# First version of a hand-synchronised LSTM-with-residual kernel: split-fp16 weights, ring-buffered input projection, two-half recurrence, blockwise output

A Trainium2 kernel in raw Bass, reviewed for correctness before it was run.

## The reference

~~~python
import numpy as np
import jax
import jax.numpy as jnp
def _softmax(x, axis=-1):
    return jax.nn.softmax(x, axis=axis)
def _gelu(x):
    return jax.nn.gelu(x, approximate=True)
def _silu(x):
    return jax.nn.silu(x)
def _sigmoid(x):
    return jax.nn.sigmoid(x)
def _layernorm(x, axis=-1, eps=1e-05):
    m = jnp.mean(x, axis=axis, keepdims=True)
    v = jnp.var(x, axis=axis, keepdims=True)
    return (x - m) / jnp.sqrt(v + eps)
def _scatter_add(tgt, idx, src, axis=0):
    return tgt.at[idx].add(src)
def _segment_sum(src, seg, n):
    return jax.ops.segment_sum(src, seg, n)
kernel_name = 'mk_cond_resid_d1_seqx_r2_7e819d'
def setup_inputs(seed: int=0):
    np.random.seed(seed)
    _w = jnp.asarray
    def _rec_inputs():
        import jax
        import jax.numpy as jnp
        _rk = jax.random.key(seed)
        x = -0.000125 + 0.9999 * jax.random.normal(jax.random.fold_in(_rk, 1), (8, 512, 512), jnp.float32)
        _lenS = 512 - jax.random.randint(jax.random.fold_in(_rk, 7), (8,), 0, max(1, 512 // 4) + 1, jnp.int32)
        _lenS2 = 512 - jax.random.randint(jax.random.fold_in(_rk, 8), (8,), 0, max(1, 512 // 4) + 1, jnp.int32)
        cond_1024 = -0.00493535 + 1.00056 * jax.random.normal(jax.random.fold_in(_rk, 11), (8, 512), jnp.float32)
        return (x, cond_1024)
    x, cond_1024 = _rec_inputs()
    def _L0_cond_setup():
        import jax, jax.numpy as jnp
        import numpy as np
        import math
        N, T, D, H = (64, 256, 512, 512)
        def lstm_forward(x, h0, Wx, Wh, b):
            Hd = h0.shape[1]
            xW = jnp.einsum('ntd,dg->ntg', x, Wx) + b
            c0 = jnp.zeros_like(h0)
            def step(carry, xw_t):
                prev_h, prev_c = carry
                a = xw_t + prev_h @ Wh
                i = jax.nn.sigmoid(a[:, :Hd])
                f = jax.nn.sigmoid(a[:, Hd:2 * Hd])
                o = jax.nn.sigmoid(a[:, 2 * Hd:3 * Hd])
                g = jnp.tanh(a[:, 3 * Hd:])
                next_c = f * prev_c + i * g
                next_h = o * jnp.tanh(next_c)
                return ((next_h, next_c), next_h)
            (_, _), hs = jax.lax.scan(step, (h0, c0), jnp.swapaxes(xW, 0, 1))
            return jnp.swapaxes(hs, 0, 1)
        key = jax.random.key(seed)
        k1, k2, k3, k4 = jax.random.split(key, 4)
        x = jax.random.normal(k1, (N, T, D), dtype=jnp.float32)
        h0 = jax.random.normal(k2, (N, H), dtype=jnp.float32)
        Wx = jax.random.normal(k3, (D, 4 * H), dtype=jnp.float32) / math.sqrt(D)
        Wh = jax.random.normal(k4, (H, 4 * H), dtype=jnp.float32) / math.sqrt(H)
        b = jnp.zeros((4 * H,), dtype=jnp.float32)
        return {'x': x, 'h0': h0, 'Wx': Wx, 'Wh': Wh, 'b': b}
    _L0_cond_all = _L0_cond_setup()
    _L0_cond_in = {k: v for k, v in _L0_cond_all.items() if k in ('Wx', 'Wh', 'b')}
    del _L0_cond_all
    return {'x': x, 'cond_1024': cond_1024, 'L0_cond_Wx': _L0_cond_in['Wx'], 'L0_cond_Wh': _L0_cond_in['Wh'], 'L0_cond_b': _L0_cond_in['b']}
def reference(x, cond_1024, L0_cond_Wx, L0_cond_Wh, L0_cond_b):
    import jax
    import jax.numpy as jnp
    def _L0_cond_ref(x, h0, Wx, Wh, b):
        import jax, jax.numpy as jnp
        import numpy as np
        import math
        N, T, D, H = (64, 256, 512, 512)
        def lstm_forward(x, h0, Wx, Wh, b):
            Hd = h0.shape[1]
            xW = jnp.einsum('ntd,dg->ntg', x, Wx) + b
            c0 = jnp.zeros_like(h0)
            def step(carry, xw_t):
                prev_h, prev_c = carry
                a = xw_t + prev_h @ Wh
                i = jax.nn.sigmoid(a[:, :Hd])
                f = jax.nn.sigmoid(a[:, Hd:2 * Hd])
                o = jax.nn.sigmoid(a[:, 2 * Hd:3 * Hd])
                g = jnp.tanh(a[:, 3 * Hd:])
                next_c = f * prev_c + i * g
                next_h = o * jnp.tanh(next_c)
                return ((next_h, next_c), next_h)
            (_, _), hs = jax.lax.scan(step, (h0, c0), jnp.swapaxes(xW, 0, 1))
            return jnp.swapaxes(hs, 0, 1)
        return lstm_forward(x, h0, Wx, Wh, b)
    x = x + _L0_cond_ref(x, cond_1024, L0_cond_Wx, L0_cond_Wh, L0_cond_b)
    return x
_drawn_inputs = setup_inputs
def setup_inputs(seed=0):
    import zlib
    import numpy as np
    out = dict(_drawn_inputs(seed))
    spreads = {'L0_cond_b': (0.0, 0.1)}
    factors = {}
    for name, (base, spread) in spreads.items():
        noise = np.random.default_rng([zlib.crc32(name.encode()), seed]).standard_normal(out[name].shape)
        drawn = base * np.exp(spread * noise) if base else spread * noise
        out[name] = jnp.asarray(drawn.astype(out[name].dtype))
    for name, factor in factors.items():
        out[name] = (out[name] * factor).astype(out[name].dtype)
    return out
~~~

## The kernel

A first version; none has passed the check yet.

The kernel runs a 512-step LSTM over 8 sequences and adds the input to every hidden state. Weights, inputs and hidden states are scaled by powers of two and split into high and low fp16 parts, so that fp16 matmuls reach near-fp32 accuracy. The input projection is computed a chunk ahead into a ring and seeded into PSUM by ScalarE, and the recurrent matmuls accumulate onto it. The hidden dimension is worked in two halves so that engines overlap. Blocks of 16 steps are transposed, added to x and stored while later steps run.

~~~python
import concourse.bass as bass
from concourse import mybir
from contextlib import ExitStack
def lstm_residual_kernel(nc, x, h0, wx, wh, b, out):
    fp32, fp16, i32 = mybir.dt.float32, mybir.dt.float16, mybir.dt.int32
    ALU = mybir.AluOpType
    ACT = mybir.ActivationFunctionType
    AX = mybir.AxisListType
    ds = bass.ds
    P = 128
    N, T, D = x.shape
    H = wh.shape[0]
    K = H // P
    GATES = 4
    TILES = GATES * H // P
    HALF_TILES = TILES // 2
    SL = K // 2
    ST = P // N
    BLOCKS = T // ST
    CHUNK_BLOCKS = 4
    CT = CHUNK_BLOCKS * ST
    CW = CT * N
    UNROLL = K
    GROUPS = ST // UNROLL
    RING = 2 * CT
    XRING = 16
    XT_RING = 2 * CHUNK_BLOCKS
    HRING = 4
    AHEAD = 2 * CHUNK_BLOCKS + 1
    FIRST_TILES = TILES + 1
    HB = SL * N
    assert K == 4 and D == H and ST * N == P and CW == 512 and XRING * 2 == BLOCKS
    H_EXP, TOP_EXP, LEAST = 14, 14, 2.0 ** -60
    ONE_EXPONENT = 1 << 23
    BIAS = 127
    WH, WX, X, H0 = range(4)
    def w_columns(half, g0, g1):
        return lambda w: w.rearrange("p k (g v c) -> p k g v c", g=GATES, v=2)[:, :, g0:g1, half, :]
    ctx = ExitStack()
    with ctx:
        def sb(name, shape, dt):
            return ctx.enter_context(nc.sbuf_tensor(name, shape, dt))
        def pb(name, shape, dt):
            return ctx.enter_context(nc.psum_tensor(name, shape, dt))
        def sem(name):
            return ctx.enter_context(nc.semaphore(name))
        wh_hi = sb("wh_hi", [P, K, TILES * P], fp16)
        wh_lo = sb("wh_lo", [P, K, TILES * P], fp16)
        wx_hi = sb("wx_hi", [P, K, TILES * P], fp16)
        wx_lo = sb("wx_lo", [P, K, TILES * P], fp16)
        proj = sb("proj", [P, RING, TILES, N], fp32)
        flat_proj = proj[:, :, :, :].rearrange("p t n b -> p (t n b)")
        wx_raw = flat_proj[:, 0:K * TILES * P].rearrange("p (k n) -> p k n", k=K)
        wh_raw = flat_proj[:, K * TILES * P:2 * K * TILES * P].rearrange("p (k n) -> p k n", k=K)
        x_rows = sb("x_rows", [P, XRING, D], fp32)
        x_stage = sb("x_stage", [P, D], fp32)
        xt_hi = sb("xt_hi", [P, K, XT_RING * P], fp16)
        xt_lo = sb("xt_lo", [P, K, XT_RING * P], fp16)
        h_hist = sb("h_hist", [P, HRING, K, P], fp32)
        h_stage = sb("h_stage", [P, K, P], fp32)
        out_rows = sb("out_rows", [P, 2, D], fp32)
        h_parts = [sb(f"h_parts{i}", [P, K, 2, N], fp16) for i in range(2)]
        gates = [sb(f"gates{v}", [P, (GATES + 1) * HB], fp32) for v in "ab"]
        summed = [sb(f"summed{v}", [P, GATES * HB], fp32) for v in "ab"]
        products = [sb(f"products{v}", [P, 2 * HB], fp32) for v in "ab"]
        o_scaled = [sb(f"o_scaled{v}", [P, HB], fp32) for v in "ab"]
        tanh_c = [sb(f"tanh_c{v}", [P, HB], fp32) for v in "ab"]
        ident = sb("ident", [P, P], fp32)
        ones = sb("ones", [GATES, P], fp32)
        b_rows = sb("b_rows", [TILES, P], fp32)
        b_scaled = sb("b_scaled", [P, TILES], fp32)
        h0_rows = sb("h0_rows", [N, H], fp32)
        h0_parts = sb("h0_parts", [P, K, 2, N], fp16)
        h0_sum = sb("h0_sum", [P, TILES, N], fp32)
        most = sb("most", [P, 4], fp32)
        most_x2 = sb("most_x2", [P, 2], fp32)
        top = sb("top", [4, 1], fp32)
        top_diag = sb("top_diag", [4, 4], fp32)
        power = sb("power", [P, 4], fp32)
        scale = sb("scale", [P, 4], fp32)
        half_scale = sb("half_scale", [P, 4], fp32)
        unit = sb("unit", [P, 1], fp32)
        bias_unit = sb("bias_unit", [P, 1], fp32)
        bias_unit_half = sb("bias_unit_half", [P, 1], fp32)
        proj_tmp = sb("proj_tmp", [P, 2], fp32)
        proj_unit = sb("proj_unit", [P, 1], fp32)
        h0_unit = sb("h0_unit", [P, 1], fp32)
        rec = [[pb(f"rec{v}{i}", [P, 512], fp32) for v in "ab"] for i in range(2)]
        p_proj = pb("p_proj", [P, CW], fp32)
        p_xt = pb("p_xt", [P, K * P], fp32)
        p_out = pb("p_out", [P, K * P], fp32)
        p_set = pb("p_set", [P, 512], fp32)
        BANK_USED = HALF_TILES * 2 * N
        def rec_tile(par, half, n):
            return rec[par][half][:, n * 2 * N:(n + 1) * 2 * N]
        s_wx_in = sem("wx_in")
        s_wh_in = sem("wh_in")
        s_small_in = sem("small_in")
        s_x_late = sem("x_late")
        s_x_in = sem("x_in")
        s_consts = sem("consts")
        s_small_t = sem("small_t")
        s_x_late_max = sem("x_late_max")
        s_most = sem("most_done")
        s_dve = sem("dve_setup")
        s_most_t = sem("most_t")
        s_top = sem("top_ready")
        s_power = sem("power_psum")
        s_scales = sem("scales_ready")
        s_wx_hi = sem("wx_hi_ready")
        s_wh_hi = sem("wh_hi_ready")
        s_wx_split = sem("wx_split")
        s_wh_split = sem("wh_split")
        s_h0_split = sem("h0_split")
        s_h0_prod = sem("h0_prod")
        s_h0_added = sem("h0_added")
        s_bank_set = sem("bank_bits_set")
        s_x_staged = sem("x_staged")
        s_xt_psum = sem("xt_psum")
        s_xt_hi = sem("xt_hi_ready")
        s_xt = sem("xt_ready")
        s_proj_psum = sem("proj_psum")
        s_proj = sem("proj_ready")
        s_seeded = sem("seeded")
        s_rec = [sem("rec_a"), sem("rec_b")]
        s_h = [sem("h_a"), sem("h_b")]
        s_summed = sem("summed_ready")
        s_gates = sem("gates_ready")
        s_products = sem("products_ready")
        s_cell = sem("cell_ready")
        s_o_scaled = sem("o_scaled_ready")
        s_tanh_c = sem("tanh_c_ready")
        s_h_made = sem("h_made")
        s_h_staged = sem("h_staged")
        s_out_psum = sem("out_psum")
        s_out_rows = sem("out_rows_ready")
        s_stored = sem("stored")
        PROJ, XT, OUT = 1, 2, 4
        xt_end = BLOCKS - AHEAD
        proj_end = BLOCKS - CHUNK_BLOCKS
        SEGMENTS = [(0, 1, PROJ | XT), (1, xt_end, PROJ | XT | OUT),
                    (xt_end, proj_end, PROJ | OUT), (proj_end, BLOCKS, OUT)]
        block = ctx.enter_context(nc.Block())
        @block.sync
        def _(sp):
            sp.dma_start(wx_raw, wx.rearrange("(k p) n -> p k n", p=P)).then_inc(s_wx_in, 16)
            sp.dma_start(b_rows[:, :], b.rearrange("(n c) -> n c", c=P)).then_inc(s_small_in, 16)
            sp.dma_start(h0_rows[:, :], h0).then_inc(s_small_in, 16)
            sp.dma_start(wh_raw, wh.rearrange("(k p) n -> p k n", p=P)).then_inc(s_wh_in, 16)
            for late in (1, 0):
                if not late:
                    sp.wait_ge(s_x_late_max, 1)
                for n in range(N):
                    half = x[n, late * XRING * ST:(late + 1) * XRING * ST, :]
                    d = sp.dma_start(x_rows[n * ST:(n + 1) * ST, :, :], half.rearrange("(s t) d -> t s d", t=ST))
                    d.then_inc(s_x_late, 16) if late else d.then_inc(s_x_in, 16 * 6)
            def store(blk):
                sp.wait_ge(s_out_rows, blk + 1)
                for n in range(N):
                    sp.dma_start(out[n, ds(blk * ST, ST), :],
                                 out_rows[n * ST:(n + 1) * ST, ds(blk % 2, 1), :].rearrange("p s d -> p (s d)")
                                 ).then_inc(s_stored, 16)
            with sp.Fori(0, XRING) as blk:
                store(blk)
                for n in range(N):
                    sp.dma_start(x_rows[n * ST:(n + 1) * ST, ds(blk % XRING, 1), :].rearrange("p s d -> p (s d)"),
                                 x[n, ds((blk + XRING) * ST, ST), :]).then_inc(s_x_in, 16)
            with sp.Fori(XRING, BLOCKS) as blk:
                store(blk)
            sp.wait_ge(s_stored, 16 * N * BLOCKS)
        @block.gpsimd
        def _(pool):
            nc.gpsimd.memset(ident[:, :], 0.0).then_inc(s_consts, 1)
            pool.wait_ge(s_consts, 1)
            nc.gpsimd.affine_select(out=ident[:, :], in_=ident[:, :], compare_op=ALU.not_equal, fill=1.0,
                                    base=0, pattern=[[-1, P]], channel_multiplier=1).then_inc(s_consts, 1)
            nc.gpsimd.memset(ones[:, :], 1.0).then_inc(s_consts, 1)
            def stage_x(blk, staged):
                nc.gpsimd.tensor_copy(x_stage[:, :], x_rows[:, ds(blk % XRING, 1), :].rearrange("p s d -> p (s d)")
                                      ).then_inc(s_x_staged, 1)
            pool.wait_ge(s_x_in, 16 * N * 6)
            with pool.Fori(0, AHEAD) as blk:
                pool.wait_ge(s_xt_psum, blk)
                stage_x(blk, blk)
            for first, end, parts in SEGMENTS:
                if not parts & (XT | OUT):
                    continue
                with pool.Fori(first, end) as blk:
                    if parts & XT:
                        pool.wait_ge(s_xt_psum, blk + AHEAD)
                        if first:
                            pool.wait_ge(s_x_in, 16 * N * blk)
                        stage_x(blk + AHEAD, blk + AHEAD)
                    if parts & OUT:
                        pool.wait_ge(s_h[0], blk * ST + 1)
                        pool.wait_ge(s_h[1], blk * ST + 1)
                        pool.wait_ge(s_out_psum, blk - 1)
                        nc.gpsimd.tensor_copy(h_stage[:, :, :].rearrange("p k c -> p (k c)"),
                                              h_hist[:, ds((blk + HRING - 1) % HRING, 1), :, :].rearrange("p s k c -> p (s k c)")
                                              ).then_inc(s_h_staged, 1)
            pool.wait_ge(s_h[0], T + 1)
            pool.wait_ge(s_h[1], T + 1)
            pool.wait_ge(s_out_psum, BLOCKS - 1)
            nc.gpsimd.tensor_copy(h_stage[:, :, :].rearrange("p k c -> p (k c)"),
                                  h_hist[:, (BLOCKS - 1) % HRING, :, :].rearrange("p k c -> p (k c)")
                                  ).then_inc(s_h_staged, 1)
        @block.tensor
        def _(pe):
            def transpose_x(count):
                pe.wait_ge(s_x_staged, count + 1)
                pe.wait_ge(s_xt, count)
                for k in range(K):
                    t = nc.tensor.transpose(p_xt[:, k * P:(k + 1) * P], x_stage[:, k * P:(k + 1) * P], ident[:, :])
                t.then_inc(s_xt_psum, 1)
            def transpose_h(count):
                pe.wait_ge(s_h_staged, count + 1)
                pe.wait_ge(s_out_rows, count)
                for k in range(K):
                    t = nc.tensor.transpose(p_out[:, k * P:(k + 1) * P], h_stage[:, k, :], ident[:, :])
                t.then_inc(s_out_psum, 1)
            def project(tile, k):
                if k == 0:
                    pe.wait_ge(s_proj, tile)
                w_col = ds((tile % TILES) * P, P)
                x_col = ds(((tile // TILES) % 2) * CW, CW)
                for i, (w, xt) in enumerate(((wx_hi, xt_hi), (wx_hi, xt_lo), (wx_lo, xt_hi))):
                    m = nc.tensor.matmul(p_proj[:, :], w[:, k, w_col], xt[:, k, x_col],
                                         start=(k == 0 and i == 0), stop=(k == K - 1 and i == 2))
                if k == K - 1:
                    m.then_inc(s_proj_psum, 1)
            def recur(par, half, tiles, ks, parts):
                for n in tiles:
                    for k in ks:
                        for w in (wh_hi, wh_lo):
                            m = nc.tensor.matmul(rec_tile(par, half, n),
                                                 w[:, k, (half * HALF_TILES + n) * P:(half * HALF_TILES + n + 1) * P],
                                                 parts[:, k, :, :].rearrange("p s b -> p (s b)"),
                                                 start=False, stop=True, skip_group_check=True)
                return m
            pe.wait_ge(s_consts, 3)
            pe.wait_ge(s_small_in, 32)
            nc.tensor.transpose(p_set[:, 0:TILES], b_rows[:, :], ident[0:TILES, 0:TILES])
            for k in range(K):
                t = nc.tensor.transpose(p_set[:, TILES + k * N:TILES + (k + 1) * N],
                                        h0_rows[:, k * P:(k + 1) * P], ident[0:N, 0:N])
            t.then_inc(s_small_t, 1)
            for par in range(2):
                for half in range(2):
                    m = nc.tensor.matmul(rec[par][half][:, 0:BANK_USED], ident[:, :], ident[:, 0:BANK_USED],
                                         start=True, stop=True)
            m.then_inc(s_bank_set, 1)
            pe.wait_ge(s_most, 1)
            nc.tensor.transpose(p_out[0:4, 0:P], most[:, :], ident[:, :]).then_inc(s_most_t, 1)
            pe.wait_ge(s_top, 1)
            nc.tensor.matmul(p_out[:, P:P + 4], ones[:, :], top_diag[:, :], start=True, stop=True).then_inc(s_power, 1)
            with pe.Fori(0, AHEAD) as blk:
                transpose_x(blk)
            pe.wait_ge(s_wx_split, 1)
            pe.wait_ge(s_xt, AHEAD)
            with pe.Fori(0, FIRST_TILES) as tile:
                for k in range(K):
                    project(tile, k)
            pe.wait_ge(s_wh_split, 1)
            pe.wait_ge(s_h0_split, 1)
            for n in range(TILES):
                for k in range(K):
                    for i, w in enumerate((wh_hi, wh_lo)):
                        m = nc.tensor.matmul(p_set[:, n * 2 * N:(n + 1) * 2 * N], w[:, k, n * P:(n + 1) * P],
                                             h0_parts[:, k, :, :].rearrange("p s b -> p (s b)"),
                                             start=(k == 0 and i == 0), stop=(k == K - 1 and i == 1))
            m.then_inc(s_h0_prod, 1)
            low, high = range(0, K // 2), range(K // 2, K)
            every, first_b, last_b = range(HALF_TILES), range(HALF_TILES // 2), range(HALF_TILES // 2, HALF_TILES)
            for first, end, parts in SEGMENTS:
                with pe.Fori(first, end) as blk:
                    with pe.Fori(0, GROUPS) as group:
                        step0 = pe.snap(blk * ST + group * UNROLL)
                        for u in range(UNROLL):
                            par, h_in = u % 2, h_parts[(u + 1) % 2]
                            pe.wait_ge(s_seeded, step0 + u + 1)
                            pe.wait_ge(s_h[0], step0 + u + 1)
                            recur(par, 0, every, low, h_in)
                            recur(par, 1, first_b, low, h_in)
                            pe.wait_ge(s_h[1], step0 + u + 1)
                            recur(par, 0, every, high, h_in).then_inc(s_rec[0], 1)
                            recur(par, 1, last_b, low, h_in)
                            recur(par, 1, every, high, h_in).then_inc(s_rec[1], 1)
                            if parts & PROJ:
                                if u == 0 and parts & XT:
                                    pe.wait_ge(s_xt, ((blk * GROUPS + group + FIRST_TILES) // TILES + 1) * CHUNK_BLOCKS)
                                if u == 0 and not parts & XT:
                                    pe.wait_ge(s_xt, BLOCKS)
                                project(blk * GROUPS + group + FIRST_TILES, u)
                    if parts & XT:
                        transpose_x(blk + AHEAD)
                    if parts & OUT:
                        transpose_h(blk - 1)
            transpose_h(BLOCKS - 1)
        @block.scalar
        def _(act):
            def split_high(raw, hi, name_sem):
                for half in range(2):
                    for g0, g1, by in ((0, 3, half_scale), (3, 4, scale)):
                        yield (raw, hi, half, g0, g1, by)
            def high_parts(raw, hi, which, done):
                for half in range(2):
                    tiles = hi[:, :, half * HALF_TILES * P:(half + 1) * HALF_TILES * P].rearrange("p k (g c) -> p k g c", g=GATES)
                    for g0, g1, by in ((0, 3, half_scale), (3, 4, scale)):
                        for k in range(K):
                            a = nc.scalar.activation(tiles[:, k, g0:g1, :], w_columns(half, g0, g1)(raw)[:, k, :, :],
                                                     ACT.Copy, scale=by[:, which:which + 1])
                a.then_inc(done, 1)
            def x_high(count):
                act.wait_ge(s_xt_psum, count + 1)
                nc.scalar.activation(xt_hi[:, :, ds((count % XT_RING) * P, P)],
                                     p_xt[:, :].rearrange("p (k c) -> p k c", k=K),
                                     ACT.Copy, scale=scale[:, X:X + 1]).then_inc(s_xt_hi, 1)
            def keep_projection(tile):
                act.wait_ge(s_proj_psum, tile + 1)
                to = proj[:, ds(((tile // TILES) % 2) * CT, CT), ds(tile % TILES, 1), :]
                nc.scalar.activation(to.rearrange("p (q t) n b -> p q t (n b)", t=ST),
                                     p_proj[:, :].rearrange("p (q b t) -> p q t b", b=N, t=ST),
                                     ACT.Identity, scale=proj_unit[:, 0:1],
                                     bias=b_scaled[:, ds(tile % TILES, 1)]).then_inc(s_proj, 1)
            def seed(step, par):
                for half in range(2):
                    a = nc.scalar.activation(
                        rec[par][half][:, 0:BANK_USED].rearrange("p (n s b) -> p n s b", s=2, b=N),
                        proj[:, ds(step % RING, 1), half * HALF_TILES:(half + 1) * HALF_TILES, :].rearrange("p t n b -> p (t n) b")
                        .unsqueeze(2).broadcast_to([P, HALF_TILES, 2, N]),
                        ACT.Copy)
                a.then_inc(s_seeded, 1)
            act.wait_ge(s_scales, 1)
            act.wait_ge(s_wx_in, 16)
            high_parts(wx_raw, wx_hi, WX, s_wx_hi)
            act.wait_ge(s_wh_in, 16)
            high_parts(wh_raw, wh_hi, WH, s_wh_hi)
            with act.Fori(0, AHEAD) as blk:
                x_high(blk)
            act.wait_ge(s_wx_split, 1)
            act.wait_ge(s_wh_split, 1)
            with act.Fori(0, FIRST_TILES) as tile:
                keep_projection(tile)
            act.wait_ge(s_bank_set, 1)
            act.wait_ge(s_h0_added, 1)
            seed(0, 0)
            for first, end, parts in SEGMENTS:
                with act.Fori(first, end) as blk:
                    with act.Fori(0, GROUPS) as group:
                        step0 = act.snap(blk * ST + group * UNROLL)
                        for u in range(UNROLL):
                            if u == UNROLL - 1 and parts & PROJ:
                                act.wait_ge(s_proj, ((step0 + UNROLL) // CT + 1) * TILES)
                            seed(step0 + u + 1, (u + 1) % 2)
                            for half in range(2):
                                turn = step0 * 2 + (2 * u + half + 1)
                                act.wait_ge(s_summed, turn)
                                nc.scalar.activation(gates[half][:, 0:GATES * HB], summed[half][:, :], ACT.Tanh,
                                                     scale=unit[:, 0:1]).then_inc(s_gates, 1)
                                act.wait_ge(s_cell, turn)
                                nc.scalar.activation(tanh_c[half][:, :], gates[half][:, GATES * HB:], ACT.Tanh,
                                                     scale=0.5).then_inc(s_tanh_c, 1)
                        if parts & PROJ:
                            keep_projection(blk * GROUPS + group + FIRST_TILES)
                    if parts & XT:
                        x_high(blk + AHEAD)
        @block.vector
        def _(dve):
            chained = [0]
            def chain(instruction):
                chained[0] += 1
                instruction.then_inc(s_dve, 1)
                dve.wait_ge(s_dve, chained[0])
            def low_parts(raw, hi, lo, which, high_done, done):
                dve.wait_ge(high_done, 1)
                for half in range(2):
                    cut = [w[:, :, half * HALF_TILES * P:(half + 1) * HALF_TILES * P].rearrange("p k (g c) -> p k g c", g=GATES)
                           for w in (hi, lo)]
                    for g0, g1, by in ((0, 3, half_scale), (3, 4, scale)):
                        for k in range(K):
                            i = nc.vector.scalar_tensor_tensor(cut[1][:, k, g0:g1, :], w_columns(half, g0, g1)(raw)[:, k, :, :],
                                                               by[:, which:which + 1], cut[0][:, k, g0:g1, :],
                                                               ALU.mult, ALU.subtract)
                i.then_inc(done, 1)
            def x_low(count):
                dve.wait_ge(s_xt_hi, count + 1)
                nc.vector.scalar_tensor_tensor(xt_lo[:, :, ds((count % XT_RING) * P, P)],
                                               p_xt[:, :].rearrange("p (k c) -> p k c", k=K), scale[:, X:X + 1],
                                               xt_hi[:, :, ds((count % XT_RING) * P, P)],
                                               ALU.mult, ALU.subtract).then_inc(s_xt, 1)
            def add_x(blk):
                dve.wait_ge(s_out_psum, blk + 1)
                nc.vector.scalar_tensor_tensor(out_rows[:, ds(blk % 2, 1), :].rearrange("p s d -> p (s d)"), p_out[:, :],
                                               2.0 ** -H_EXP, x_rows[:, ds(blk % XRING, 1), :].rearrange("p s d -> p (s d)"),
                                               ALU.mult, ALU.add).then_inc(s_out_rows, 1)
            for half in range(2):
                nc.vector.memset(gates[half][:, GATES * HB:], 0.0)
            for half in range(2):
                nc.vector.memset(h_parts[1][:, half * SL:(half + 1) * SL, :, :], 0.0).then_inc(s_h[half], 1)
            def most_of(to, of, axis):
                return nc.vector.tensor_reduce(to, of, axis=axis, op=ALU.max, apply_absolute_value=True)
            dve.wait_ge(s_wx_in, 16)
            most_of(most[:, WX:WX + 1], wx_raw, AX.XY)
            dve.wait_ge(s_wh_in, 16)
            most_of(most[:, WH:WH + 1], wh_raw, AX.XY)
            dve.wait_ge(s_small_t, 1)
            most_of(most[:, H0:H0 + 1], p_set[:, TILES:TILES + K * N], AX.X)
            dve.wait_ge(s_x_late, 16 * N)
            most_of(most_x2[:, 1:2], x_rows[:, :, :], AX.XY).then_inc(s_x_late_max, 1)
            dve.wait_ge(s_x_in, 16 * N * 6)
            chain(most_of(most_x2[:, 0:1], x_rows[:, :, :], AX.XY))
            dve.wait_ge(s_x_late_max, 1)
            nc.vector.tensor_reduce(most[:, X:X + 1], most_x2[:, :], axis=AX.X, op=ALU.max).then_inc(s_most, 1)
            dve.wait_ge(s_most_t, 1)
            chain(nc.vector.tensor_reduce(top[:, :], p_out[0:4, 0:P], axis=AX.X, op=ALU.max))
            chain(nc.vector.tensor_scalar(top[:, :], top[:, :], LEAST, None, ALU.max))
            chain(nc.vector.tensor_scalar(top[:, :].bitcast(i32), top[:, :].bitcast(i32), (255 << 23), None, ALU.bitwise_and))
            nc.vector.tensor_scalar(top_diag[:, :], ident[0:4, 0:4], top[:, 0:1], None, ALU.mult).then_inc(s_top, 1)
            dve.wait_ge(s_power, 1)
            chain(nc.vector.tensor_copy(power[:, :], p_out[:, P:P + 4]))
            chain(nc.vector.tensor_scalar(scale[:, :].bitcast(i32), power[:, :].bitcast(i32), -1.0,
                                          float((2 * BIAS + TOP_EXP) * ONE_EXPONENT), ALU.mult, ALU.add))
            nc.vector.tensor_scalar(half_scale[:, :], scale[:, :], 0.5, None, ALU.mult)
            nc.vector.tensor_scalar(unit[:, :], power[:, WH:WH + 1], 2.0 ** -(TOP_EXP + H_EXP), None, ALU.mult)
            chain(nc.vector.tensor_scalar(bias_unit[:, :], scale[:, WH:WH + 1], 2.0 ** (H_EXP - 1), None, ALU.mult))
            nc.vector.tensor_scalar(bias_unit_half[:, :], bias_unit[:, :], 0.5, None, ALU.mult)
            nc.vector.tensor_scalar(h0_unit[:, :], power[:, H0:H0 + 1], 2.0 ** (H_EXP - 1 - TOP_EXP), None, ALU.mult)
            chain(nc.vector.tensor_scalar(proj_tmp[:, 0:1], bias_unit[:, :], 2.0 ** (-2 * TOP_EXP), None, ALU.mult))
            chain(nc.vector.tensor_tensor(proj_tmp[:, 1:2], proj_tmp[:, 0:1], power[:, X:X + 1], ALU.mult))
            chain(nc.vector.tensor_tensor(proj_unit[:, :], proj_tmp[:, 1:2], power[:, WX:WX + 1], ALU.mult))
            for half in range(2):
                b_t = p_set[:, 0:TILES].rearrange("p (g v s) -> p g v s", g=GATES, v=2)[:, :, half, :]
                to = b_scaled[:, half * HALF_TILES:(half + 1) * HALF_TILES].rearrange("p (g s) -> p g s", g=GATES)
                nc.vector.tensor_scalar(to[:, 0:3, :], b_t[:, 0:3, :], bias_unit_half[:, 0:1], None, ALU.mult)
                nc.vector.tensor_scalar(to[:, 3:4, :], b_t[:, 3:4, :], bias_unit[:, 0:1], None, ALU.mult)
            h0_t = p_set[:, TILES:TILES + K * N].rearrange("p (k b) -> p k b", k=K)
            chain(nc.vector.tensor_scalar(h0_parts[:, :, 0, :], h0_t, scale[:, H0:H0 + 1], None, ALU.mult))
            nc.vector.scalar_tensor_tensor(h0_parts[:, :, 1, :], h0_t, scale[:, H0:H0 + 1], h0_parts[:, :, 0, :],
                                           ALU.mult, ALU.subtract).then_inc(s_h0_split, 1)
            nc.vector.tensor_copy(proj_tmp[:, 0:1], proj_tmp[:, 1:2]).then_inc(s_scales, 1)
            low_parts(wx_raw, wx_hi, wx_lo, WX, s_wx_hi, s_wx_split)
            low_parts(wh_raw, wh_hi, wh_lo, WH, s_wh_hi, s_wh_split)
            with dve.Fori(0, AHEAD) as blk:
                x_low(blk)
            dve.wait_ge(s_h0_prod, 1)
            chain(nc.vector.tensor_reduce(h0_sum[:, :, :], p_set[:, 0:TILES * 2 * N].rearrange("p (n s b) -> p n b s", s=2, b=N),
                                          axis=AX.X, op=ALU.add))
            dve.wait_ge(s_proj, FIRST_TILES)
            nc.vector.scalar_tensor_tensor(proj[:, 0, :, :], h0_sum[:, :, :], h0_unit[:, 0:1], proj[:, 0, :, :],
                                           ALU.mult, ALU.add).then_inc(s_h0_added, 1)
            for first, end, parts in SEGMENTS:
                with dve.Fori(first, end) as blk:
                    with dve.Fori(0, GROUPS) as group:
                        step0 = dve.snap(blk * ST + group * UNROLL)
                        for u in range(UNROLL):
                            for half in range(2):
                                turn = step0 * 2 + (2 * u + half + 1)
                                s0 = half * SL
                                gate = gates[half]
                                h_out = h_parts[u % 2]
                                dve.wait_ge(s_rec[half], step0 + u + 1)
                                nc.vector.tensor_reduce(summed[half][:, :].rearrange("p (n b) -> p n b", b=N),
                                                        rec[u % 2][half][:, 0:BANK_USED].rearrange("p (n s b) -> p n b s", s=2, b=N),
                                                        axis=AX.X, op=ALU.add).then_inc(s_summed, 1)
                                dve.wait_ge(s_gates, turn)
                                nc.vector.scalar_tensor_tensor(products[half][:, :], gate[:, 0:2 * HB], 1.0, gate[:, 3 * HB:5 * HB],
                                                               ALU.add, ALU.mult).then_inc(s_products, 1)
                                dve.wait_ge(s_products, turn)
                                nc.vector.scalar_tensor_tensor(gate[:, 4 * HB:5 * HB], products[half][:, HB:2 * HB], 0.5,
                                                               products[half][:, 0:HB], ALU.mult, ALU.add).then_inc(s_cell, 1)
                                nc.vector.tensor_scalar(o_scaled[half][:, :], gate[:, 2 * HB:3 * HB], 1.0, 2.0 ** (H_EXP - 1),
                                                        ALU.add, ALU.mult).then_inc(s_o_scaled, 1)
                                dve.wait_ge(s_o_scaled, turn)
                                dve.wait_ge(s_tanh_c, turn)
                                o3 = o_scaled[half][:, :].rearrange("p (s b) -> p s b", s=SL)
                                tc3 = tanh_c[half][:, :].rearrange("p (s b) -> p s b", s=SL)
                                hist = h_hist[:, ds(blk % HRING, 1), s0:s0 + SL, :].rearrange("p r s (b t) -> p (r s) b t", t=ST)
                                hist = hist[:, :, :, ds(group * UNROLL + u, 1)].rearrange("p s b t -> p s (b t)")
                                nc.vector.tensor_tensor(hist, o3, tc3, ALU.mult).then_inc(s_h_made, 1)
                                nc.vector.tensor_tensor(h_out[:, s0:s0 + SL, 0, :], o3, tc3, ALU.mult).then_inc(s_h_made, 1)
                                dve.wait_ge(s_h_made, turn * 2)
                                nc.vector.tensor_tensor(h_out[:, s0:s0 + SL, 1, :], hist, h_out[:, s0:s0 + SL, 0, :],
                                                        ALU.subtract).then_inc(s_h[half], 1)
                    if parts & XT:
                        x_low(blk + AHEAD)
                    if parts & OUT:
                        if first > 1:
                            dve.wait_ge(s_stored, 16 * N * (blk - 2))
                        add_x(blk - 1)
            dve.wait_ge(s_stored, 16 * N * (BLOCKS - 2))
            add_x(BLOCKS - 1)
_INS = ["x", "cond_1024", "L0_cond_Wx", "L0_cond_Wh", "L0_cond_b"]
_OUTS = [((8, 512, 512), "float32")]
def kernel(**inputs):
    import numpy as _np
    import concourse.bacc as _bacc
    from concourse import mybir as _mybir
    from concourse.bass_utils import run_bass_kernel_spmd as _run
    nc = _bacc.Bacc("TRN2", target_bir_lowering=False, num_devices=1)
    arrays, args = {}, []
    for name in _INS:
        a = _np.ascontiguousarray(inputs[name])
        arrays[f"in_{name}_dram"] = a
        args.append(nc.dram_tensor(f"in_{name}_dram", a.shape, _mybir.dt.from_np(a.dtype), kind="ExternalInput").ap())
    for i, (shape, dtype) in enumerate(_OUTS):
        dt = _mybir.dt.from_np(_np.dtype(dtype))
        args.append(nc.dram_tensor(f"out_{i}_dram", shape, dt, kind="ExternalOutput").ap())
    lstm_residual_kernel(nc, *args)
    r = _run(nc, [arrays], core_ids=[0])
    got = tuple(r.results[0][f"out_{i}_dram"] for i in range(len(_OUTS)))
    return got[0]
~~~

## The check

The check is the build for the chip, then a run in the instruction-level simulator with its race detector on. The run must end, and the outputs must be finite and agree with the reference within bounds. The ways it can end:

A. it passes
B. a data race: two accesses to the same memory (SBUF, PSUM or DRAM) that nothing orders, a PSUM bank conflict among them
C. a semaphore race: a wait that different increments can meet, or an increment or clear that is not ordered with a wait and can change what the wait sees
D. deadlock or hang: instructions wait on each other for ever, whether the build finds the cycle, the simulator stops, or the run times out
E. NaN or inf turns up in an output or on the way
F. wrong values: finite, but they differ from the reference by more than the check allows
G. a read of memory that was never written or still holds another tile's data, or an access out of bounds
H. the build refuses the kernel: no space, an operand or instruction that the hardware rules do not allow, or a check of the builder such as low-precision accumulation
I. the chip stops the program with an error

## The review, before the run

**Space and build.** SBUF comes to about 198 KiB per partition and PSUM to exactly eight banks. The raw weights alias `proj`, and ScalarE waits for `s_wx_split` and `s_wh_split` before it overwrites them. The least usual build item is `then_inc(s_x_in, 16 * 6)`. It is a multiple of 16, which the Trainium skill's page "DMA: Bandwidth & Descriptors" allows for.

**Setup.** Dependent VectorE operations go through `chain`. `s_scales` follows every scale and bias. The exponent arithmetic uses multiples of 2^23, which are exact in fp32. `proj_unit`, `h0_unit` and `unit` agree with the doubled seed and the half-scaled sigmoid gates.

**PSUM.** A `start=True` matmul sets the written bits of the 128 used columns in each `rec` bank. ScalarE seeds do not change those bits, so the `start=False` matmuls accumulate onto the seed. The seed for step s+1 follows `s_summed` of step s-1. `p_xt`, `p_proj` and `p_set` are each handed over by a wait.

**Recurrence.** `s_h` starts at 1 from the memsets, and step s waits for s+1. `turn` is 2s+half+1, and `s_h_made` waits for `turn * 2`. `h_parts[s%2]` is rewritten only after `s_rec` of step s, so PE has finished step s-1. The cell algebra is right, with the stored cell equal to 2c.

**Projection counts.** 17 + 28·4 = 129 tiles are made. The extra tile 128 overwrites slots whose chunk 6 has already been seeded. The waits at `u == UNROLL - 1` are met exactly: group 15 needs 32 and has 17+15. No deadlock appears. `s_h_staged`, `s_out_psum` and `s_out_rows` each reach 32.

**x refill.** Block blk stages block blk+9, which needs refills through blk-7. That is 768 + 128(blk-6) = 128·blk, matching `pool.wait_ge(s_x_in, 16 * N * blk)`. Several refills share this semaphore, a smaller worry.

**Doubtful: the xt ring at start-up.** `XT_RING` is 8 and `AHEAD` is 9. Before any projection, `with act.Fori(0, AHEAD) as blk: x_high(blk)` and the matching `x_low` loop run blocks 0 to 8. Block 8 lands in slot 8 % 8 = 0, over block 0. PE waits for `s_xt` ≥ 9 and only then projects chunk 0 from columns 0..511. Steps 0..15 therefore use x of steps 128..143. Every access is ordered, so this is no race, but the output is wrong. In steady state the overwrite is safe, because the overwritten chunk is projected by then.

**Least trusted: reuse of `out_rows`.** It has two slots. `add_x(blk - 1)` rewrites the slot that `store(blk - 3)` reads by DMA. The only guard is `if first > 1: dve.wait_ge(s_stored, 16 * N * (blk - 2))`. The segment for blocks 1..22 has `first == 1`, so none of those trips waits for `s_stored`.

At blk 3, `add_x(2)` writes `out_rows[:, 0]`, which the eight DMAs of `store(0)` read. SP waits for `s_out_rows` before issuing those DMAs and never for their completion inside the loop. The only other path back from SP is the pool's wait on `s_x_in`. At blk 3 it asks for 384, which the initial 768 already covers.

At blk ≥ 7 that wait reaches only refill blk-7. Even if same-queue order were granted, it would cover `store(blk-7)` and not `store(blk-3)`. VectorE's write is unordered with the DMA read. In time the store very probably finishes long before, but a detector that checks ordering reports it.

This occurs in the fourth block, before the final comparison can show the wrong first 16 steps. If the detector looked only at overlap in time, the fault would surface as wrong values.

A 3%, B 60%, C 4%, D 2%, E 1%, F 22%, G 1%, H 6%, I 1%.

Forecast: B

## The result

The version failed with a data race.

~~~text
RaceCondition: Single-core race (core 0)
WRITE(out_rows) without proper synchronization with prior op READ(out_rows) that updates stored to 16, but this WRITE only waited on stored >= 0. The prior op is SDMA packets on HWDGE queue of SP (qSPDynamicHW) engines 0,1,2,3,4,5,6,7,8,9,10,11,12,13,14,15 (#20 on engine 0).
Prior Instruction I-95 :  SP DMACopy out=[dt.float32@out_0_dram_set:R[SP_tmp_85][[512, 16], [1, 512]], R64[SP_bcreg1_lo:SP_bcreg1_hi]] in=[dt.float32@out_rows_set:R[SP_tmp_93][[1024, 16], [1, 512]], R64[SP_bcreg1_lo:SP_bcreg1_hi]] queue=qSPDynamicHW mode=Copy oob_is_err=True cce_op=AluOpType.bypass single_packet=False ant_dge_precooked=True  update:S[stored]+=16
Current Instruction I-4570 : DVE TensorScalarPtr out=[dt.float32@out_rows_set:R[DVE_tmp_4568][[1024, 128], [1, 512]]] in=[dt.float32@p_out_set:[[512, 128], [1, 512]], 0.00006103515625, dt.float32@x_rows_set:R[DVE_tmp_4577][[8192, 128], [1, 512]]] op0=AluOpType.mult reverse0=False op1=AluOpType.add reverse1=False apply_transpose=False is_tensor_scalar_addr=False is_scalar_tensor_tensor=True is_tensor_tensor_scan=False negate_second_output=False  update:S[out_rows_ready]++1
~~~

## The repair

A later version passed the same check. Against the failing version:

~~~diff
--- before.py
+++ after.py
@@ -253,13 +253,14 @@
             nc.tensor.transpose(p_out[0:4, 0:P], most[:, :], ident[:, :]).then_inc(s_most_t, 1)
             pe.wait_ge(s_top, 1)
             nc.tensor.matmul(p_out[:, P:P + 4], ones[:, :], top_diag[:, :], start=True, stop=True).then_inc(s_power, 1)
-            with pe.Fori(0, AHEAD) as blk:
+            with pe.Fori(0, XT_RING) as blk:
                 transpose_x(blk)
             pe.wait_ge(s_wx_split, 1)
-            pe.wait_ge(s_xt, AHEAD)
+            pe.wait_ge(s_xt, XT_RING)
             with pe.Fori(0, FIRST_TILES) as tile:
                 for k in range(K):
                     project(tile, k)
+            transpose_x(XT_RING)
             pe.wait_ge(s_wh_split, 1)
             pe.wait_ge(s_h0_split, 1)
             for n in range(TILES):
@@ -298,10 +299,6 @@
             transpose_h(BLOCKS - 1)
         @block.scalar
         def _(act):
-            def split_high(raw, hi, name_sem):
-                for half in range(2):
-                    for g0, g1, by in ((0, 3, half_scale), (3, 4, scale)):
-                        yield (raw, hi, half, g0, g1, by)
             def high_parts(raw, hi, which, done):
                 for half in range(2):
                     tiles = hi[:, :, half * HALF_TILES * P:(half + 1) * HALF_TILES * P].rearrange("p k (g c) -> p k g c", g=GATES)
@@ -335,12 +332,13 @@
             high_parts(wx_raw, wx_hi, WX, s_wx_hi)
             act.wait_ge(s_wh_in, 16)
             high_parts(wh_raw, wh_hi, WH, s_wh_hi)
-            with act.Fori(0, AHEAD) as blk:
+            with act.Fori(0, XT_RING) as blk:
                 x_high(blk)
             act.wait_ge(s_wx_split, 1)
             act.wait_ge(s_wh_split, 1)
             with act.Fori(0, FIRST_TILES) as tile:
                 keep_projection(tile)
+            x_high(XT_RING)
             act.wait_ge(s_bank_set, 1)
             act.wait_ge(s_h0_added, 1)
             seed(0, 0)
@@ -440,7 +438,7 @@
             nc.vector.tensor_copy(proj_tmp[:, 0:1], proj_tmp[:, 1:2]).then_inc(s_scales, 1)
             low_parts(wx_raw, wx_hi, wx_lo, WX, s_wx_hi, s_wx_split)
             low_parts(wh_raw, wh_hi, wh_lo, WH, s_wh_hi, s_wh_split)
-            with dve.Fori(0, AHEAD) as blk:
+            with dve.Fori(0, XT_RING) as blk:
                 x_low(blk)
             dve.wait_ge(s_h0_prod, 1)
             chain(nc.vector.tensor_reduce(h0_sum[:, :, :], p_set[:, 0:TILES * 2 * N].rearrange("p (n s b) -> p n b s", s=2, b=N),
@@ -448,6 +446,7 @@
             dve.wait_ge(s_proj, FIRST_TILES)
             nc.vector.scalar_tensor_tensor(proj[:, 0, :, :], h0_sum[:, :, :], h0_unit[:, 0:1], proj[:, 0, :, :],
                                            ALU.mult, ALU.add).then_inc(s_h0_added, 1)
+            x_low(XT_RING)
             for first, end, parts in SEGMENTS:
                 with dve.Fori(first, end) as blk:
                     with dve.Fori(0, GROUPS) as group:
@@ -484,10 +483,9 @@
                     if parts & XT:
                         x_low(blk + AHEAD)
                     if parts & OUT:
-                        if first > 1:
-                            dve.wait_ge(s_stored, 16 * N * (blk - 2))
+                        dve.wait_ge(s_stored, 16 * N * (blk - 1))
                         add_x(blk - 1)
-            dve.wait_ge(s_stored, 16 * N * (BLOCKS - 2))
+            dve.wait_ge(s_stored, 16 * N * (BLOCKS - 1))
             add_x(BLOCKS - 1)
 _INS = ["x", "cond_1024", "L0_cond_Wx", "L0_cond_Wh", "L0_cond_b"]
 _OUTS = [((8, 512, 512), "float32")]
~~~

## Which parts matter

Each of these was run through the same check:

- the repair without its part at lines 443 to 443 (from `with dve.Fori(0, AHEAD) as blk:`) of the failing version: passed the check
- only the part of the repair at lines 256 to 259 (from `with pe.Fori(0, AHEAD) as blk:`) of the failing version: deadlocked ("DeadlockException: Deadlock detected! / simulate(): machine quiescent with 6 timeline(s) still parked — deadlock: /   core 0 I-400: parked on SemWait { wait: SyncWait { sync_type: semaphore, id: 123, ant_name: Some("xt_psum"), wait_mode: sem_ge_imm, wait_value: Some(9), wait_reg: None }, receive_overhead_ns: 35 }")
- only the part of the repair at lines 263 to 263 (from `pe.wait_ge(s_wh_split, 1)`) of the failing version: failed with a data race ("RaceCondition: Single-core race (core 0) / READ(x_stage) without proper synchronization with prior op WRITE(x_stage) which is Pool instruction #18, but this READ is only synchronized with Pool instructions through #17. / Prior Instruction I-400 :  PL TensorCopy wait:S[xt_psum]>=9 out=[dt.float32@x_stage_set:[[512, 128], [1, 512]]] in=[dt.float32@x_rows_set+4608:[[8192, 128], [1, 512]]]  update:S[x_staged]++1")
- only the part of the repair at lines 301 to 338 (from `def split_high(raw, hi, name_sem):`) of the failing version: deadlocked ("DeadlockException: Deadlock detected! / simulate(): machine quiescent with 5 timeline(s) still parked — deadlock: /   core 0 I-412: parked on SemWait { wait: SyncWait { sync_type: semaphore, id: 123, ant_name: Some("xt_psum"), wait_mode: sem_ge_reg, wait_value: None, wait_reg: Some("Pool_tmp_408") }, receive_overhead_ns: 8 }")
- only the part of the repair at lines 344 to 344 (from `act.wait_ge(s_bank_set, 1)`) of the failing version: failed with a data race ("PsumBankConflict: PSUM bank conflict (core 0): DVE READ(p_xt) and the earlier PE WRITE(p_xt) both use PSUM bank 5, partitions 0-31, and nothing orders them: the earlier instruction is PE instruction #2479 and engine DVE is only synchronized with PE instructions through #2472. Two engines may not access one 2048-byte PSUM bank within the same 32-partition quadrant at the same time, reads included and whether or not their bytes overlap (here partitions 0-127 on PE and 0-127 on DVE): the bank is one single-ported RAM per partition and the hardware does not ")
- only the part of the repair at lines 443 to 443 (from `with dve.Fori(0, AHEAD) as blk:`) of the failing version: deadlocked ("DeadlockException: Deadlock detected! / simulate(): machine quiescent with 6 timeline(s) still parked — deadlock: /   core 0 I-4109: parked on SemWait { wait: SyncWait { sync_type: semaphore, id: 119, ant_name: Some("h0_prod"), wait_mode: sem_ge_imm, wait_value: Some(1), wait_reg: None }, receive_overhead_ns: 7 }")

## Why

**The fault.** `out_rows` has two slots, chosen by `ds(blk % 2, 1)`. `add_x(blk - 1)` rewrites the slot that the eight DMAs of `store(blk - 3)` read. VectorE's only wait on their completion inside the loop stands behind `if first > 1:`. The segment `(1, xt_end, PROJ | XT | OUT)` covers blocks 1 to 22 and has `first == 1`, so none of its trips waits on `s_stored`.

**The message.** The prior read "updates stored to 16". That is the first increment of `s_stored`, so it is the first DMA of `store(0)`, reading slot 0. `add_x(0)` comes before it, through `sp.wait_ge(s_out_rows, blk + 1)`. `add_x(1)` writes slot 1. The first later write to slot 0 is `add_x(2)`, at blk = 3. The current instruction has add_x's operands (`p_out`, 2^-14, `x_rows`) and "only waited on stored >= 0", which means no wait. The trip is counted from the code; the message does not print it.

**The cure.** The repair drops the guard and waits for `16 * N * (blk - 1)`. At blk = 3 that is 256. By then SP can have issued only stores 0 and 1, because store 2 needs the `s_out_rows` increment of `add_x(2)`. The full count therefore proves that both stores are complete. This is real ordering, not a silenced check.

The change of threshold matters too. With `blk - 2` the wait at blk = 3 would be 128, and increments of stores 0 and 1 could make it up together. The Trainium skill's page "DMA: Bandwidth & Descriptors" warns of this for DMAs in flight that share a semaphore. The last wait is raised in the same way, from `BLOCKS - 2` to `BLOCKS - 1`. Removing the guard alone and keeping `blk - 2` was not run.

**The other hunks.** They have nothing to do with this race. They take block 8 out of the start-up loops, because `XT_RING` is 8 and block 8 would overwrite block 0 in `xt_hi` and `xt_lo` before chunk 0 is projected. By the code this gives the first 16 steps the wrong projection, and the state carries the error on. The failing run stopped before any comparison, so no run shows it. Removing `split_high` deletes an unused generator.

**The runs of parts.** Every single part shown belongs to the xt move, and each lacks its partners:
- PE alone (256): ACT's `x_high(8)`, placed before `keep_projection`, needs a ninth transpose. PE's next transpose now stands in the block loop, after the projections, and the projection's tile 1 needs `keep_projection`. The printed waiter is a wait for `xt_psum` ≥ 9.
- ACT alone (301): PE waits for `s_xt` ≥ 9 before projecting, and DVE's `x_low(8)` needs the ninth `s_xt_hi`. ACT's next `x_high` stands after projections that PE has not made.
- DVE alone (443): DVE is parked on `h0_prod`. PE makes those products only after `pe.wait_ge(s_xt, AHEAD)`, and DVE's ninth `s_xt` increment now stands after its own wait.
- The added calls alone (263, 344) are duplicates. One rereads `x_stage` while Pool refills it. The other adds an extra `s_xt_hi` count, so `x_low` of block 9 no longer waits for ACT's matching `x_high` and thus for PE's transpose.

The repair without line 443 passed. DVE then runs `x_low(8)` twice, from the same `p_xt`, and the surplus `s_xt` count is covered by the `s_h` waits.

**Not settled.** The `out_rows` hunk was not run alone. Both passing runs contain it. Alone, it should remove this report and leave the wrong projection of the first block (not run).

## On a chip

Nothing in the code orders the write after the DMA read, so a store delayed by about two blocks would send block 2's rows to block 0's place in the output, with no error. The Trainium skill's page "DMA: Bandwidth & Descriptors" gives a DMA a fixed cost of about 2 µs, so the store would probably be finished by then. No run on a chip is shown.

## The review in hindsight

The review forecast B and named the reported pair: "At blk 3, `add_x(2)` writes `out_rows[:, 0]`, which the eight DMAs of `store(0)` read." Two steps decided it. It read the guard against the segment list, and it then looked for any other path back from SP and showed that the `s_x_in` wait at 384 is covered by the initial 768.

It also put the faults in the right order, with the race in the fourth block before any comparison of values. Its account of the xt ring matches what the repair changes, though no run shows that fault by itself.

There is one real gap. The review faulted the wait only for being skipped and did not test its threshold. `16 * N * (blk - 2)` is the count for stores through blk-3, but store blk-2 adds to the same semaphore, so trips that do execute it are not proved safe either. It had noticed such sharing for `s_x_in`, calling it "a smaller worry", but did not carry the question over to `s_stored`. The repair raises both thresholds and leaves the `s_x_in` wait as it was.

## What to carry to other kernels

When a buffer has a few slots and DMAs read it, find for every loop segment the wait that proves the old read complete, and check that no build-time condition drops it. Then ask how many DMAs can be in flight on that semaphore: a threshold proves one transfer complete only if later transfers cannot supply the count. When a ring is primed before its consumer starts, compare the priming depth with the ring size. If one stage is moved in a chain of engines, move its partners as well: most of the single-part runs here deadlocked, and the others raced.
